# A change to a kernel

A Trainium2 kernel in Tile for eight cores. Each change is traced through the code before it is run; then its result is given, and at the end why.

## The reference

~~~python
import numpy as np
import jax
import jax.numpy as jnp
def _softmax(x, axis=-1):
    return jax.nn.softmax(x, axis=axis)
def _gelu(x):
    return jax.nn.gelu(x, approximate=True)
def _silu(x):
    return jax.nn.silu(x)
def _sigmoid(x):
    return jax.nn.sigmoid(x)
def _layernorm(x, axis=-1, eps=1e-05):
    m = jnp.mean(x, axis=axis, keepdims=True)
    v = jnp.var(x, axis=axis, keepdims=True)
    return (x - m) / jnp.sqrt(v + eps)
def _scatter_add(tgt, idx, src, axis=0):
    return tgt.at[idx].add(src)
def _segment_sum(src, seg, n):
    return jax.ops.segment_sum(src, seg, n)
kernel_name = 'mk_adj_resnorm_d1_adj_r2_546442'
def setup_float32(seed: int=0):
    np.random.seed(seed)
    _w = jnp.asarray
    def _rec_inputs():
        import jax
        import jax.numpy as jnp
        _gk = jax.random.key(0)
        x = 7.22e-05 + 1 * jax.random.normal(jax.random.fold_in(_gk, 1), (16, 512, 256), jnp.float32)
        _w = (1.0 + jnp.arange(512, dtype=jnp.float32)) ** (-0.5)
        _w = _w / _w.mean()
        _pij = jnp.clip(0.0078125 * _w[:, None] * _w[None, :], 0.0, 1.0)
        _a = jax.random.uniform(jax.random.fold_in(_gk, 2), (512, 512)) < _pij
        _a = jnp.logical_or(_a, jnp.swapaxes(_a, -1, -2))
        _a = jnp.logical_or(_a, jnp.eye(512, dtype=bool))
        _af = _a.astype(jnp.float32)
        _af = _af * jax.random.uniform(jax.random.fold_in(_gk, 3), (512, 512), jnp.float32, 0.05, 0.00390622)
        adj = _af
        return (x, adj)
    x, adj = _rec_inputs()
    def _L0_gnn_setup():
        import jax, jax.numpy as jnp
        import numpy as np
        B, N, D, T = (64, 128, 256, 3)
        def _lin(v, W, b):
            return jnp.einsum('...i,oi->...o', v, W) + b
        key = jax.random.key(0)
        ks = jax.random.split(key, 12)
        s2 = 1.0 / np.sqrt(2 * D)
        s1 = 1.0 / np.sqrt(D)
        return {'x': jax.random.normal(ks[0], (B, N, D), jnp.float32), 'in_mat': jax.random.uniform(ks[1], (N, N), jnp.float32) / N, 'out_mat': jax.random.uniform(ks[2], (N, N), jnp.float32) / N, 'w3_w': jax.random.normal(ks[3], (D, 2 * D), jnp.float32) * s2, 'w3_b': jnp.zeros((D,), jnp.float32), 'u3_w': jax.random.normal(ks[4], (D, D), jnp.float32) * s1, 'u3_b': jnp.zeros((D,), jnp.float32), 'w4_w': jax.random.normal(ks[5], (D, 2 * D), jnp.float32) * s2, 'w4_b': jnp.zeros((D,), jnp.float32), 'w5_w': jax.random.normal(ks[6], (D, 2 * D), jnp.float32) * s2, 'w5_b': jnp.zeros((D,), jnp.float32), 'u5_w': jax.random.normal(ks[7], (D, D), jnp.float32) * s1, 'u5_b': jnp.zeros((D,), jnp.float32)}
    _L0_gnn_all = _L0_gnn_setup()
    _L0_gnn_in = {k: v for k, v in _L0_gnn_all.items() if k in ('w3_w', 'w3_b', 'u3_w', 'u3_b', 'w4_w', 'w4_b', 'w5_w', 'w5_b', 'u5_w', 'u5_b')}
    del _L0_gnn_all
    return {'x': x, 'adj': adj, 'L0_gnn_w3_w': _L0_gnn_in['w3_w'], 'L0_gnn_w3_b': _L0_gnn_in['w3_b'], 'L0_gnn_u3_w': _L0_gnn_in['u3_w'], 'L0_gnn_u3_b': _L0_gnn_in['u3_b'], 'L0_gnn_w4_w': _L0_gnn_in['w4_w'], 'L0_gnn_w4_b': _L0_gnn_in['w4_b'], 'L0_gnn_w5_w': _L0_gnn_in['w5_w'], 'L0_gnn_w5_b': _L0_gnn_in['w5_b'], 'L0_gnn_u5_w': _L0_gnn_in['u5_w'], 'L0_gnn_u5_b': _L0_gnn_in['u5_b']}
def reference_float32(x, adj, L0_gnn_w3_w, L0_gnn_w3_b, L0_gnn_u3_w, L0_gnn_u3_b, L0_gnn_w4_w, L0_gnn_w4_b, L0_gnn_w5_w, L0_gnn_w5_b, L0_gnn_u5_w, L0_gnn_u5_b):
    import jax
    import jax.numpy as jnp
    def _L0_gnn_ref(x, in_mat, out_mat, w3_w, w3_b, u3_w, u3_b, w4_w, w4_b, w5_w, w5_b, u5_w, u5_b):
        import jax, jax.numpy as jnp
        import numpy as np
        B, N, D, T = (64, 128, 256, 3)
        def _lin(v, W, b):
            return jnp.einsum('...i,oi->...o', v, W) + b
        h = x
        for _ in range(T):
            a_in = jnp.einsum('nm,bmd->bnd', in_mat, h)
            a_out = jnp.einsum('nm,bmd->bnd', out_mat, h)
            av = jnp.concatenate([a_in, a_out], axis=-1)
            z = jax.nn.sigmoid(_lin(av, w3_w, w3_b) + _lin(h, u3_w, u3_b))
            r = jax.nn.sigmoid(_lin(av, w4_w, w4_b) + _lin(h, u3_w, u3_b))
            hv = jnp.tanh(_lin(av, w5_w, w5_b) + _lin(r * h, u5_w, u5_b))
            h = (1.0 - z) * h + z * hv
        return h
    x = _layernorm(x + _L0_gnn_ref(x, adj, adj, L0_gnn_w3_w, L0_gnn_w3_b, L0_gnn_u3_w, L0_gnn_u3_b, L0_gnn_w4_w, L0_gnn_w4_b, L0_gnn_w5_w, L0_gnn_w5_b, L0_gnn_u5_w, L0_gnn_u5_b), axis=-1)
    return x
_drawn_inputs = setup_float32
def setup_float32(seed=0):
    import zlib
    import numpy as np
    out = dict(_drawn_inputs(seed))
    spreads = {'L0_gnn_w3_b': (0.0, 0.46),
     'L0_gnn_u3_b': (0.0, 0.406),
     'L0_gnn_w4_b': (0.0, 0.8),
     'L0_gnn_w5_b': (0.0, 0.1),
     'L0_gnn_u5_b': (0.0, 0.1)}
    factors = {'L0_gnn_w3_w': 2.889, 'L0_gnn_w4_w': 7.03}
    for name, (base, spread) in spreads.items():
        noise = np.random.default_rng([zlib.crc32(name.encode()), seed]).standard_normal(out[name].shape)
        drawn = base * np.exp(spread * noise) if base else spread * noise
        out[name] = jnp.asarray(drawn.astype(out[name].dtype))
    for name, factor in factors.items():
        out[name] = (out[name] * factor).astype(out[name].dtype)
    return out
def setup_inputs():
    return {k: jnp.asarray(v).astype(jnp.bfloat16) for k, v in setup_float32(0).items()}
def reference(**inputs):
    out = reference_float32(**{k: v.astype(jnp.float32) for k, v in inputs.items()})
    return jax.tree.map(lambda v: v.astype(jnp.bfloat16), out)
~~~

## The kernel

This version passes the check below.

~~~python
from concourse import bass, mybir
from concourse.masks import make_identity
from concourse.replica_groups import get_cc_xor_peer_info
BF = mybir.dt.bfloat16
F32 = mybir.dt.float32
I32 = mybir.dt.int32
ACT = mybir.ActivationFunctionType
ALU = mybir.AluOpType
EPS = 1e-5
T = 3
GROUPS = [list(range(8))]
PIECES = [(b, t) for b in range(2) for t in range(4)]
NEAR_FAR = (2, 3, 4, 5, 6, 7)
ARRIVALS = [(ci, lo, hi) for ci in range(8) for lo, hi in ([(1, 3), (4, 7)] if ci in NEAR_FAR else [(1, 7)])]
def input_shard_spec():
    return {"x": (("core_a", "core_b", "hbm"), None, None)}
def kernel(tc, ins, outs):
    nc = tc.nc
    out = outs[0]
    x, adj = ins["x"], ins["adj"]
    with (
        tc.sbuf_pool(name="c", bufs=1) as c,
        tc.sbuf_pool(name="w", bufs=2) as w,
        tc.sbuf_pool(name="s", bufs=4) as s,
        tc.psum_pool(name="pa", bufs=2) as pa,
        tc.psum_pool(name="pr", bufs=2) as pr,
        tc.psum_pool(name="pv", bufs=2) as pv,
        tc.psum_pool(name="pt", bufs=2) as pt,
        tc.manual_schedule(engines={mybir.EngineType.PE, mybir.EngineType.DVE, mybir.EngineType.Activation, mybir.EngineType.Pool}),
    ):
        xt = [c.tile([128, 4, 256], BF, name=f"x{b}") for b in range(2)]
        xv = [x[b].rearrange("(t p) d -> p t d", t=4) for b in range(2)]
        adj_sb = c.tile([128, 4, 512], BF, name="adj_sb")
        adjv = adj.rearrange("(t p) m -> p t m", t=4)
        adjT = c.tile([128, 4, 512], BF, name="adjT")
        xT = [c.tile([128, 2, 512], BF, name=f"xT{b}") for b in range(2)]
        rawT = {n: c.tile([128, 4, 256], BF, name=f"raw_{n}") for n in ("w4", "w5")}
        raw_w3 = c.tile([128, 2, 512], BF, name="raw_w3")
        WT = {n: c.tile([128, 2, 256], BF, name=f"{n}T") for n in ("u3", "w4", "w5", "d", "u5")}
        def wT(dst, n):
            nc.sync.dma_start_transpose(out=dst[:], in_=ins[f"L0_gnn_{n}_w"][:, :])
        nc.sync.dma_start(out=adj_sb[:, 0:1, :], in_=adjv[:, 0:1, :])
        nc.scalar.dma_start(out=adj_sb[:, 1:2, :], in_=adjv[:, 1:2, :])
        nc.sync.dma_start(out=adj_sb[:, 2:3, :], in_=adjv[:, 2:3, :])
        nc.scalar.dma_start(out=adj_sb[:, 3:4, :], in_=adjv[:, 3:4, :])
        dummy = c.tile([128, 512], BF, name="dummy")
        nc.vector.memset(dummy[:], 0.0)
        warm = s.tile([128, 1], F32, name="warm")
        nc.scalar.activation(warm[:], dummy[:, 0:1], ACT.Sigmoid)
        nc.sync.dma_start(out=xt[0][:], in_=xv[0])
        nc.sync.dma_start_transpose(out=xT[0][:], in_=x[0, :, :])
        wT(WT["u3"], "u3")
        wT(rawT["w4"], "w4")
        wT(rawT["w5"], "w5")
        wT(WT["u5"], "u5")
        nc.sync.dma_start(out=xt[1][:], in_=xv[1])
        nc.sync.dma_start_transpose(out=xT[1][:], in_=x[1, :, :])
        ident = c.tile([128, 128], BF, name="ident")
        make_identity(nc, ident[:])
        brows = c.tile([128, 128], BF, name="brows")
        nc.gpsimd.memset(brows[:], 0.0)
        for i, n in enumerate(("w3", "u3", "w4", "w5", "u5")):
            nc.gpsimd.dma_start(out=brows[2 * i:2 * i + 2, :], in_=ins[f"L0_gnn_{n}_b"].rearrange("(o p) -> o p", p=128))
        nc.gpsimd.dma_start(out=raw_w3[:], in_=ins["L0_gnn_w3_w"].rearrange("(o p) k -> p o k", p=128))
        nident = c.tile([128, 128], BF, name="nident")
        nc.gpsimd.tensor_scalar(nident[:], ident[:], -1.0, None, ALU.mult)
        zero = c.tile([128, 1], F32, name="zero")
        nc.gpsimd.memset(zero[:], 0.0)
        mhalf = c.tile([128, 2], F32, name="mhalf")
        nc.gpsimd.memset(mhalf[:], -0.5)
        bias = c.tile([128, 3, 2], F32, name="bias")
        bcol = c.tile([128, 5, 2], F32, name="bcol")
        def bias_cols():
            ps = pt.tile([128, 128], BF, name="ps_t")
            nc.tensor.transpose(ps[:], brows[:], ident[:])
            nc.vector.tensor_copy(bcol[:], ps[:, 0:10].rearrange("p (i o) -> p i o", o=2))
            for i, (a, b) in enumerate(((0, 1), (2, 1), (3, 4))):
                nc.gpsimd.tensor_add(bias[:, i, :], bcol[:, a, :], bcol[:, b, :])
        brow = c.tile([128, 256], BF, name="brow")
        nc.gpsimd.memset(brow[:], 0.0)
        for i, n in enumerate(("w5", "u5")):
            nc.sync.dma_start(out=brow[i:i + 1, :], in_=ins[f"L0_gnn_{n}_b"].rearrange("(a d) -> a d", a=1))
        ones = c.tile([128, 128], BF, name="ones")
        nc.gpsimd.memset(ones[:], 1.0)
        recv = [c.tile([128, 8, 256], BF, name=f"recv{i}") for i in range(len(PIECES))]
        ybf = [t[:, 0, :] for t in recv]
        stats9 = [c.tile([128, 9], F32, name=f"stats{i}") for i in range(len(PIECES))]
        for n in (512, 512, 512, 512, 256):
            ps = pv.tile([128, n], F32, name="ps_v")
            nc.tensor.matmul(ps[:], dummy[:, 0:128], dummy[:, 0:n], start=True, stop=True)
        def evac(o, i, eng):
            if eng == "v":
                nc.vector.tensor_copy(o, i)
            else:
                nc.scalar.copy(o, i)
        for t in range(4):
            ps = (pt if t % 2 else pa).tile([128, 4, 128], BF, name="ps_t" if t % 2 else "ps_a")
            for k in range(4):
                nc.tensor.transpose(ps[:, k, :], adj_sb[:, t, k * 128:(k + 1) * 128], ident[:])
            evac(adjT[:, :, t * 128:(t + 1) * 128], ps[:], "vavv"[t])
        s_w3 = c.tile([128, 2, 256], BF, name="s_w3")
        hT = [xT[0], xT[1]]
        htok = [xt[0], xt[1]]
        def mm(ps, W, src, o, start=False, stop=False):
            for k in range(2):
                nc.tensor.matmul(ps[:], W[:, k, o * 128:(o + 1) * 128], src[k], start=start and k == 0, stop=stop and k == 1, skip_group_check=True)
        class Step:
            def __init__(self, b, cols):
                self.b, self.cols = b, cols
                self.n = n = cols.stop - cols.start
                self.h = [hT[b][:, k, cols] for k in range(2)]
                self.aT = w.tile([128, 2, n], BF, name=f"aT_{n}")
                self.r = w.tile([128, 2, n], BF, name=f"r_{n}")
                self.z = w.tile([128, 2, n], BF, name=f"z_{n}")
                self.v = w.tile([128, 2, n], BF, name=f"v_{n}")
                self.rh = w.tile([128, 2, n], BF, name=f"rh_{n}")
                self.new = w.tile([128, 2, n], BF, name=f"new{b}_{n}")
            def agg(self, d, width=512):
                ps = pa.tile([128, self.n], F32, name="ps_a")
                for j in range(0, 512, width):
                    for k in range(4):
                        nc.tensor.matmul(ps[:, j:j + width], htok[self.b][:, k, d * 128:(d + 1) * 128], adjT[:, k, j:j + width], start=j == k == 0, stop=k == 3, skip_group_check=True)
                evac(self.aT[:, d, :], ps[:], "a")
            def hu(self):
                self.a = [self.aT[:, k, :] for k in range(2)]
                self.R = [pr.tile([128, self.n], F32, name="ps_r") for _ in range(2)]
                for o in range(2):
                    mm(self.R[o], WT["u3"], self.h, o, start=True)
            def w4(self):
                for o in range(2):
                    mm(self.R[o], WT["w4"], self.a, o, stop=True)
                    nc.scalar.activation(self.r[:, o, :], self.R[o][:], ACT.Sigmoid, bias=bias[:, 1, o:o + 1])
            def reset(self):
                for o in range(2):
                    nc.vector.tensor_mul(self.rh[:, o, :], self.r[:, o, :], self.h[o])
            def gate_r(self):
                self.w4()
                self.reset()
            def gate_v(self):
                self.V = [pv.tile([128, self.n], F32, name="ps_v") for _ in range(2)]
                for o in range(2):
                    mm(self.V[o], WT["w5"], self.a, o, start=True)
            def gate_z(self):
                for o in range(2):
                    mm(self.R[o], WT["d"], self.a, o, stop=True)
                    nc.scalar.activation(self.z[:, o, :], self.R[o][:], ACT.Sigmoid, bias=bias[:, 0, o:o + 1])
                nc.vector.tensor_mul(self.r[:], self.z[:], hT[self.b][:, :, self.cols])
                nc.vector.tensor_sub(self.r[:], hT[self.b][:, :, self.cols], self.r[:])
            def cand(self):
                for o in range(2):
                    mm(self.V[o], WT["u5"], [self.rh[:, k, :] for k in range(2)], o, stop=True)
                    nc.scalar.activation(self.v[:, o, :], self.V[o][:], ACT.Tanh, bias=bias[:, 2, o:o + 1])
            def zv(self, o):
                nc.vector.tensor_mul(self.v[:, o, :], self.v[:, o, :], self.z[:, o, :])
            def state(self, o):
                nc.vector.tensor_add(self.new[:, o, :], self.v[:, o, :], self.r[:, o, :])
            def out_v(self):
                self.cand()
                for o in range(2):
                    self.zv(o)
                    self.state(o)
            def to_tok(self):
                ht = w.tile([128, 4, 256], BF, name=f"htok{self.b}")
                for o in range(2):
                    nc.sync.dma_start_transpose(out=ht[:, :, o * 128:(o + 1) * 128], in_=self.new[:, o, :])
                return ht
        class Norm:
            def tok(self, t, src, I=None, start=False, stop=False):
                for o in range(2):
                    nc.tensor.matmul(self.Y[t][:, o * 128:(o + 1) * 128], src[:, o, t * 128:(t + 1) * 128], (I or ident)[:], start=start and o == 0, stop=stop, skip_group_check=True)
            def stats(self, t):
                self.st[t] = stats9[self.ci + t]
                nc.vector.bn_stats(self.st[t][:, 0:6], self.Y[t])
            def aggr(self, t):
                nc.vector.bn_aggr(self.mv[:, t, :], self.st[t][:])
            def rstd(self, t):
                nc.gpsimd.tensor_tensor(self.rs[:, t:t + 1], self.mv[:, t, 1:2], mhalf[:, 0:1], ALU.pow)
            def sd(self, t):
                nc.scalar.activation(self.rs[:, t:t + 1], self.mv[:, t, 1:2], ACT.Sqrt, bias=zero[:])
            def inv(self, t):
                nc.vector.reciprocal(self.rs[:, t:t + 1], self.rs[:, t:t + 1])
            def neg(self, t):
                self.nm = s.tile([128, 1], F32, name="nm")
                nc.vector.scalar_tensor_tensor(self.nm[:], self.mv[:, t, 0:1], -1.0, self.rs[:, t:t + 1], ALU.mult, ALU.mult)
            def apply(self, t, engine):
                mv, rs, y, ps = self.mv[:, t, 0:1], self.rs[:, t:t + 1], ybf[self.ci + t], self.Y[t]
                if engine == "a":
                    nc.scalar.activation(y, ps, ACT.Identity, bias=self.nm[:], scale=rs)
                else:
                    nc.vector.tensor_scalar(y, ps, mv, rs, ALU.subtract, ALU.mult)
            def center(self, t):
                nc.vector.tensor_scalar(ybf[self.ci + t], self.Y[t], self.mv[:, t, 0:1], None, ALU.subtract)
            def scale(self, t):
                nc.vector.tensor_scalar(ybf[self.ci + t], ybf[self.ci + t], self.rs[:, t:t + 1], None, ALU.mult)
        class Last(Norm):
            def __init__(self, b, t0, nt, hx):
                self.b, self.nt, self.n = b, nt, nt * 128
                self.cols = slice(t0 * 128, (t0 + nt) * 128)
                self.ci = b * 4 + t0
                self.h = [hT[b][:, k, self.cols] for k in range(2)]
                self.hf = hT[b][:, :, self.cols]
                self.hx = hx
                for n in ("l_a", "l_r", "l_z", "l_v", "l_rh", "l_p"):
                    setattr(self, n[2:], w.tile([128, 2, self.n], BF, name=f"{n}{self.n}"))
                self.V, self.st, self.Y = [None] * 2, [None] * 2, [None] * 2
                self.mv = s.tile([128, 2, 2], F32, name="mv")
                self.rs = s.tile([128, 2], F32, name="rs")
            def agg(self, engines):
                if self.nt == 2:
                    P = [pa.tile([128, 256], F32, name="ps_a")[:] for _ in range(2)]
                else:
                    A = pa.tile([128, 2, 128], F32, name="ps_a")
                    P = [A[:, d, :] for d in range(2)]
                for d in range(2):
                    for k in range(4):
                        nc.tensor.matmul(P[d], htok[self.b][:, k, d * 128:(d + 1) * 128], adjT[:, k, self.cols], start=k == 0 and (self.nt == 2 or d == 0), stop=k == 3, skip_group_check=True)
                    if self.nt == 2:
                        evac(self.a[:, d, :], P[d], engines[d])
                if self.nt == 1:
                    evac(self.a[:], A[:], engines)
            def front(self):
                if self.nt == 2:
                    self.R = [pr.tile([128, 256], F32, name="ps_r")[:] for _ in range(2)]
                else:
                    R = pr.tile([128, 2, 128], F32, name="ps_r")
                    self.R = [R[:, o, :] for o in range(2)]
                for o in range(2):
                    for k in range(2):
                        nc.tensor.matmul(self.R[o], WT["u3"][:, k, o * 128:(o + 1) * 128], self.h[k], start=k == 0 and (self.nt == 2 or o == 0), stop=False, skip_group_check=True)
            def gate(self, os, W, dst, bi):
                for o in os:
                    for k in range(2):
                        nc.tensor.matmul(self.R[o], WT[W][:, k, o * 128:(o + 1) * 128], self.a[:, k, :], start=False, stop=k == 1, skip_group_check=True)
                for o in os:
                    nc.scalar.activation(dst[:, o, :], self.R[o], ACT.Sigmoid, bias=bias[:, bi, o:o + 1])
            def gate_r(self):
                for os in ([0], [1]) if self.nt == 2 else ([0, 1],):
                    self.gate(os, "w4", self.r, 1)
            def gate_z(self, *os):
                self.gate(os, "d", self.z, 0)
            def rhm(self, sl=slice(0, 2)):
                nc.vector.tensor_mul(self.rh[:, sl, :], self.r[:, sl, :], self.hf[:, sl, :])
            def gate_v(self, o):
                if o == 0:
                    self.V = pv.tile([128, 2, 256], F32, name="ps_v")
                mm(self.V[:, o, :], WT["w5"], [self.a[:, k, :] for k in range(2)], o, start=o == 0)
            def out_k(self, k):
                for o in range(2):
                    nc.tensor.matmul(self.V[:, o, :], WT["u5"][:, k, o * 128:(o + 1) * 128], self.rh[:, k, :], start=False, stop=k == 1, skip_group_check=True)
            def tanh(self):
                for o in range(2):
                    nc.scalar.activation(self.v[:, o, :], self.V[:, o, :], ACT.Tanh, bias=bias[:, 2, o:o + 1])
            def zv(self):
                nc.vector.tensor_sub(self.p[:], self.v[:], self.hf)
                nc.vector.tensor_mul(self.v[:], self.p[:], self.z[:])
            def residual(self):
                nc.vector.tensor_add(self.v[:], self.v[:], self.hx)
            def gate_vt(self, i):
                sl = slice(i * 128, i * 128 + 128)
                V = pv.tile([128, 2, 128], F32, name="ps_v")
                for o in range(2):
                    mm(V[:, o, :], WT["w5"], [self.a[:, k, sl] for k in range(2)], o, start=o == 0)
                    nc.tensor.matmul(V[:, o, :], brow[:, o * 128:(o + 1) * 128], ones[:], start=False, stop=False, skip_group_check=True)
                self.V[i] = V
            def out_vt(self, i):
                sl = slice(i * 128, i * 128 + 128)
                for o in range(2):
                    mm(self.V[i][:, o, :], WT["u5"], [self.rh[:, k, sl] for k in range(2)], o, stop=True)
                nc.scalar.activation(self.v[:, :, sl], self.V[i][:], ACT.Tanh)
            def zh(self):
                nc.vector.tensor_mul(self.p[:], self.z[:], self.hf)
            def hx_zh(self):
                nc.vector.tensor_sub(self.hx, self.hx, self.p[:])
            def zvt(self, i):
                sl = slice(i * 128, i * 128 + 128)
                nc.vector.tensor_mul(self.v[:, :, sl], self.v[:, :, sl], self.z[:, :, sl])
            def tok_s(self, t):
                self.Y[t] = pt.tile([128, 256], F32, name="ps_t")[:]
                self.tok(t, self.v, start=True, stop=True)
            def tok_x(self, t):
                pool, name = (pt, "ps_t") if self.nt == 2 else (pa, "ps_a")
                self.Y[t] = pool.tile([128, 256], F32, name=name)[:]
                self.tok(t, self.hx, start=True)
        def h_plus_x(b, t0, eng):
            hx = c.tile([128, 2, 256], BF, name=f"hx{b}{t0}")
            cols = slice(t0 * 128, t0 * 128 + 256)
            eng.tensor_add(hx[:], hT[b][:, :, cols], xT[b][:, :, cols])
            return hx
        def halves_sum(n):
            for o in range(2):
                sl = slice(o * 128, (o + 1) * 128)
                nc.vector.tensor_add(WT[n][:, :, sl], rawT[n][:, 0:2, sl], rawT[n][:, 2:4, sl])
        full = slice(0, 512)
        A = Step(0, full)
        A.agg(0, 128)
        bias_cols()
        A.agg(1)
        A.hu()
        nc.vector.tensor_add(s_w3[:], raw_w3[:, :, 0:256], raw_w3[:, :, 256:512])
        ps = pt.tile([128, 2, 256], BF, name="ps_t")
        for k in range(2):
            for o in range(2):
                nc.tensor.transpose(ps[:, k, o * 128:(o + 1) * 128], s_w3[:, o, k * 128:(k + 1) * 128], ident[:])
        halves_sum("w4")
        A.w4()
        halves_sum("w5")
        nc.vector.tensor_sub(WT["d"][:], ps[:], WT["w4"][:])
        A.reset()
        A.gate_v()
        A.gate_z()
        A.out_v()
        seq = [(1, i, full, None) for i in range(1)]
        for i in range(1, T - 1):
            seq += [(0, i, full, None), (1, i, full, None)]
        def finish(st):
            htok[st.b] = st.to_tok()
            hT[st.b] = st.new
        finish(A)
        for t in stats9:
            nc.gpsimd.memset(t[:, 6:8], 0.0)
            nc.gpsimd.memset(t[:, 8:9], 256 * EPS)
        for b, i, cols, _ in seq:
            S = Step(b, cols)
            S.agg(0)
            S.agg(1)
            S.hu()
            S.gate_r()
            S.gate_v()
            S.gate_z()
            if (b, i) != (1, T - 2):
                S.out_v()
                finish(S)
                if (b, i) == (0, T - 2):
                    hx00, hx02 = (h_plus_x(0, t0, nc.gpsimd) for t0 in (0, 2))
        S.cand()
        C0 = Last(0, 0, 2, hx00[:])
        C0.agg("aa")
        C0.front()
        C0.gate_r()
        S.zv(0)
        S.state(0)
        S.zv(1)
        C0.rhm(slice(0, 1))
        S.state(1)
        C0.rhm(slice(1, 2))
        finish(S)
        hx10 = h_plus_x(1, 0, nc.gpsimd)
        with tc.collective(replica_groups=GROUPS, shared_outs=[t[:, 1:8] for t in recv], sems=len(ARRIVALS)) as cc:
            ov = out.rearrange("(r b) (t p) d -> b t p r d", b=2, t=4)
            def send(*cis):
                for arm in tc.SwitchCoreId([mybir.EngineType.Pool]):
                    rank = arm.logical % 8
                    if rank:
                        peer = get_cc_xor_peer_info(arm.logical, rank, node_id_4=arm.node_id_4)
                        for ci in cis:
                            g = next(i for i, (cj, lo, hi) in enumerate(ARRIVALS) if cj == ci and lo <= rank <= hi)
                            cc.remote_dma(recv[ci][:, rank], ybf[ci], remote_sem=cc.sems[g], pid=peer.peer_pid, routing_id=peer.peer_routing_id, dma_engine_mask=peer.peer_dma_mask)
                    elif 0 in cis:
                        cc.wait_entry_barrier(synchronizes=[t[:, 1:8] for t in recv])
            def store(*cis):
                for arm in tc.SwitchCoreId([mybir.EngineType.Pool, mybir.EngineType.SP]):
                    if arm.logical % 8:
                        continue
                    inc = [bin(get_cc_xor_peer_info(arm.logical + r, r, node_id_4=arm.node_id_4).peer_dma_mask).count("1") if r else 0 for r in range(8)]
                    for i, (ci, lo, hi) in enumerate(ARRIVALS):
                        if ci not in cis:
                            continue
                        b, t = PIECES[ci]
                        cc.wait_inc(cc.sems[i], sum(inc[lo:hi + 1]), acquire=[recv[ci][:, lo:hi + 1]])
                        lo = lo if lo > 1 else 0
                        nc.sync.dma_start(out=ov[b, t, :, lo:hi + 1, :], in_=recv[ci][:, lo:hi + 1])
            C1, C2 = Last(0, 2, 2, hx02[:]), Last(1, 0, 2, hx10[:])
            def new_v(L, P=None):
                L.gate_v(0)
                L.gate_v(1)
                if P:
                    P.tok_s(0)
                    P.tok_s(1)
                L.gate_z(0)
                L.out_k(0)
                L.gate_z(1)
                L.out_k(1)
                L.tanh()
            hx12 = h_plus_x(1, 2, nc.vector)
            new_v(C0)
            C1.agg("va")
            C1.front()
            C0.zv()
            C0.residual()
            C1.gate_r()
            C1.rhm(slice(0, 1))
            C1.rhm(slice(1, 2))
            new_v(C1, C0)
            C0.stats(0)
            C0.aggr(0)
            C0.rstd(0)
            C0.stats(1)
            C0.aggr(1)
            C0.rstd(1)
            C0.apply(0, "v")
            C2.agg("va")
            C0.neg(1)
            C0.apply(1, "a")
            send(0)
            send(1)
            store(0, 1)
            C2.front()
            C1.zv()
            C1.tok_x(0)
            C2.gate_r()
            C1.tok(0, C1.v, stop=True)
            C1.tok_x(1)
            C1.tok(1, C1.v, stop=True)
            C2.gate_vt(0)
            C1.stats(0)
            C1.aggr(0)
            C1.rstd(0)
            C2.rhm()
            C1.stats(1)
            C1.neg(0)
            C1.aggr(1)
            C1.rstd(1)
            C2.gate_z(0)
            C2.gate_z(1)
            C2.gate_vt(1)
            C1.apply(0, "a")
            send(2)
            C2.zh()
            C2.hx_zh()
            C1.neg(1)
            C2.out_vt(0)
            C2.out_vt(1)
            D, E = (Last(1, 2 + i, 1, hx12[:, :, i * 128:(i + 1) * 128]) for i in range(2))
            D.agg("a")
            C1.apply(1, "a")
            E.agg("a")
            C2.zvt(0)
            C2.zvt(1)
            store(2, 3)
            send(3)
            C2.tok_x(0)
            C2.tok(0, C2.v, stop=True)
            for L in (D, E):
                L.front()
                L.gate_r()
            C2.tok_x(1)
            C2.tok(1, C2.v, stop=True)
            C2.stats(0)
            C2.aggr(0)
            C2.rstd(0)
            C2.center(0)
            D.rhm()
            C2.stats(1)
            C2.scale(0)
            C2.aggr(1)
            E.rhm()
            C2.rstd(1)
            send(4)
            D.gate_z(0, 1)
            D.gate_vt(0)
            D.out_vt(0)
            E.gate_z(0, 1)
            E.gate_vt(0)
            D.zh()
            D.zvt(0)
            C2.neg(1)
            C2.apply(1, "a")
            E.zh()
            store(4, 5)
            send(5)
            D.tok_x(0)
            D.tok(0, D.p, nident)
            D.tok(0, D.v, stop=True)
            E.out_vt(0)
            D.stats(0)
            D.aggr(0)
            D.rstd(0)
            E.tok_x(0)
            E.tok(0, E.p, nident)
            E.zvt(0)
            E.tok(0, E.v, stop=True)
            D.center(0)
            D.scale(0)
            E.stats(0)
            E.aggr(0)
            E.sd(0)
            E.center(0)
            E.inv(0)
            E.scale(0)
            store(6, 7)
            send(6, 7)
~~~

## The check

Each version is built for the chip and then run in the instruction-level simulator with its race detector on. The run must end, and the outputs must be finite and agree with the reference within bounds. A version can fail by a data race, a semaphore race, a deadlock, NaN or inf, wrong values, a read of memory that it has not written, or a refusal by the build. The simulator fills memory that was never written with NaN and refuses most reads of bytes that still belong to an earlier tile. Tile gives a tile its slot at its first write; tiles of one tag take their slots in the order in which the code first writes them, while other ready work may be reordered; a deadlock over slots is found when the kernel is built.

## Change 1, to the kernel above

~~~diff
--- before.py
+++ after.py
@@ -64,8 +64,6 @@
         nc.gpsimd.dma_start(out=raw_w3[:], in_=ins["L0_gnn_w3_w"].rearrange("(o p) k -> p o k", p=128))
         nident = c.tile([128, 128], BF, name="nident")
         nc.gpsimd.tensor_scalar(nident[:], ident[:], -1.0, None, ALU.mult)
-        zero = c.tile([128, 1], F32, name="zero")
-        nc.gpsimd.memset(zero[:], 0.0)
         mhalf = c.tile([128, 2], F32, name="mhalf")
         nc.gpsimd.memset(mhalf[:], -0.5)
         bias = c.tile([128, 3, 2], F32, name="bias")
@@ -175,10 +173,6 @@
                 nc.vector.bn_aggr(self.mv[:, t, :], self.st[t][:])
             def rstd(self, t):
                 nc.gpsimd.tensor_tensor(self.rs[:, t:t + 1], self.mv[:, t, 1:2], mhalf[:, 0:1], ALU.pow)
-            def sd(self, t):
-                nc.scalar.activation(self.rs[:, t:t + 1], self.mv[:, t, 1:2], ACT.Sqrt, bias=zero[:])
-            def inv(self, t):
-                nc.vector.reciprocal(self.rs[:, t:t + 1], self.rs[:, t:t + 1])
             def neg(self, t):
                 self.nm = s.tile([128, 1], F32, name="nm")
                 nc.vector.scalar_tensor_tensor(self.nm[:], self.mv[:, t, 0:1], -1.0, self.rs[:, t:t + 1], ALU.mult, ALU.mult)
@@ -192,6 +186,10 @@
                 nc.vector.tensor_scalar(ybf[self.ci + t], self.Y[t], self.mv[:, t, 0:1], None, ALU.subtract)
             def scale(self, t):
                 nc.vector.tensor_scalar(ybf[self.ci + t], ybf[self.ci + t], self.rs[:, t:t + 1], None, ALU.mult)
+            def center_neg(self, t):
+                nc.scalar.activation(ybf[self.ci + t], self.Y[t], ACT.Identity, bias=self.mv[:, t, 0:1], scale=-1.0)
+            def scale_neg(self, t):
+                nc.vector.tensor_scalar(ybf[self.ci + t], ybf[self.ci + t], self.rs[:, t:t + 1], -1.0, ALU.mult, ALU.mult)
         class Last(Norm):
             def __init__(self, b, t0, nt, hx):
                 self.b, self.nt, self.n = b, nt, nt * 128
@@ -479,13 +477,13 @@
             E.tok(0, E.p, nident)
             E.zvt(0)
             E.tok(0, E.v, stop=True)
-            D.center(0)
-            D.scale(0)
+            D.center_neg(0)
+            D.scale_neg(0)
+            send(6)
             E.stats(0)
             E.aggr(0)
-            E.sd(0)
+            E.rstd(0)
             E.center(0)
-            E.inv(0)
             E.scale(0)
             store(6, 7)
-            send(6, 7)
+            send(7)
~~~

### Trace

1. The diff, hunk by hunk.
 - Setup: the `zero` tile (`[128, 1]` F32, pool `c`) and its Pool memset go.
 - `Norm`: `sd` (ACT Sqrt) and `inv` (DVE reciprocal) go.
 - `Norm`: `center_neg` (ACT, PSUM `Y[t]` to `ybf`, bias `mv[:, t, 0:1]`, scale -1.0) and `scale_neg` (DVE, in place on `ybf`, by `rs` and by -1.0) are added.
 - Tail, D: `center`/`scale` become `center_neg`/`scale_neg` on `recv[6][:, 0]`, followed by `send(6)`.
 - Tail, E: `sd` and `inv` become `rstd(0)` on Pool, writing tag `rs`.
 - Tail: `send(6, 7)` after the store becomes `send(7)`. The remote semaphores are those of pieces 6 and 7.

2. Removed names. `zero` occurs only in `bias=zero[:]` inside `sd`. `sd` and `inv` are called only by E, and both calls go. No reader is left, and DVE and ACT lose only waits on their own removed instructions. This closes by the deleted lines.

3. Algebra of D. An ACTIVATE computes `func(scale * in + bias)` by the Trainium skill's ScalarE page. With Identity, scale -1 and bias mean, this is mean - Y. `scale_neg` then forms (mean - Y) * rs * (-1) = (Y - mean) * rs, the same as `center` plus `scale`. The intermediate in `ybf` is bf16, as `center` also left it. Negation costs no precision, so there is one rounding after centring and one after scaling, as before.

4. Legality of the operands. `center_neg` reads F32 PSUM `[128, 256]`, writes bf16 SBUF and takes a `[128, 1]` F32 SBUF bias with an immediate scale. ScalarE may read PSUM, and it takes scale and bias as immediates or per-partition pointers. `scale_neg` has one tensor stream, one pointer scalar and one fp32 immediate, both operators `mult`. Its input and output are the same `[128, 256]` bytes, not a shifted overlap, so the two-port split cannot read a value that another element has overwritten. All operands start at partition 0. Nothing here breaks a rule.

5. Who writes what D reads? `D.tok(0, D.v, stop=True)` completes `D.Y[0]`; `D.stats(0)` reads it; `D.aggr(0)` writes `D.mv[:, 0, :]`; `D.rstd(0)` writes `D.rs[:, 0:1]`. All of these stand before `D.center_neg(0)` in the code. Tile tracks the accesses: ACT waits for `aggr`, and DVE's `scale_neg` waits for ACT's write of `ybf[6]` and Pool's write of `rs`. Could `scale_neg` run ahead of ACT? It reads the bytes that `center_neg` writes, so it is a tracked read-after-write across engines. Closed.

6. PSUM banks. Pools `pa`, `pr`, `pv`, `pt` have two one-bank slots each, eight banks in all. The last first-writes of `ps_a` are D.agg, E.agg, D.Y, E.Y, so D.Y and E.Y sit in different slots. While ACT reads D.Y, PE may write E.Y and DVE may read E.Y: another bank. On D.Y itself, `D.stats` on DVE comes before the ACT read because `aggr` needs it and `center_neg` needs `aggr`. Does a later tile need D.Y's slot? E.Y takes the slot of E.agg, whose `evac` to `E.a` was on ACT long before. No further `ps_a` is written. Closed.

7. Slots of `mv` and `rs`, both `bufs=4`. Five objects use them: C0, C1, C2, D, E. First writes of `rs` run C0.rstd, C1.rstd, C2.rstd, D.rstd, and now E.rstd on Pool where ACT wrote before. E therefore reuses C0's slot. C0's readers are `C0.apply(0, "v")` on DVE, `C0.neg(1)` on DVE and `C0.apply(1, "a")` on ACT; all precede `send(0)`, which Pool issues long before E.rstd. `E.mv` reuses C0's `mv` with the same early readers. `D.mv` gains an ACT reader, but no sixth tile follows. Tag `nm` still has four tiles, as neither new method makes one.

8. E's value. Is `mv[:, 0, 1:2]` fit for `pow`? The memsets put zeros in columns 6:8 and `256 * EPS` in column 8 of every `stats9`, and `bn_aggr` takes all nine columns, so D and E have variance plus EPS alike. `stats9[7]` is included by `for t in stats9`. `mhalf` is -0.5, so `pow` gives 1/sqrt(var + EPS), equal to the removed Sqrt and reciprocal. The input is SBUF, so Pool may read it. `E.scale` on DVE reads `rs` after Pool's write.

9. Queue cycle. Pool now runs D.rstd, `send(6)`, E.rstd, `store(6, 7)`, `send(7)`.
 - `send(6)` waits for `D.scale_neg` on DVE, which waits for ACT `center_neg` and Pool `D.rstd`.
 - ACT's queue before `center_neg` ends with `E.out_vt`'s Tanh, which needs PE work standing in the code before it.
 - DVE before `scale_neg` has `E.zvt(0)`, which needs that Tanh.
 - PE's `E.tok(0, E.v, stop=True)` needs `E.zvt`, not D's normalisation.
 - E.rstd needs `E.aggr`, which follows `scale_neg` on DVE and needs nothing from Pool after `send(6)`.
 Every wait listed here points backwards in code order, so these waits form no cycle.

10. Rank 0's store. Could its Pool block in `store(6, 7)` before producing what it needs? `E.rstd` now stands on Pool before the store, and `E.scale` is on DVE. Had the order been reversed, own slot 0 of `recv[7]` would have hung behind the wait; as printed, it does not. The arrivals come from ranks 1 to 7, whose store arms do nothing by `if arm.logical % 8: continue`, and which issue `send(6)` and `send(7)` without needing rank 0 beyond the barrier already passed at `send(0)`.

11. Semaphore counts. For ci = 6, ranks 1 to 3 raise the semaphore of (6,1,3) and ranks 4 to 7 that of (6,4,7); ci = 7 has its own two. Each rank still sends each piece once: 6 in the new call, 7 in the last. The waits `sum(inc[lo:hi + 1])` are unchanged, and no semaphore serves two pieces, so an earlier send of 6 cannot satisfy a wait for 7. The send reads `ybf[6]` after `scale_neg`, and nothing rewrites that slot. In the rank 0 arm of `send(6)` the `elif 0 in cis` is false, as in `send(2)`.

12. Memory of the arriving slots. The new ACT write touches only `recv[6][:, 0, :]`; remote writes land at indices 1 to 7. They are disjoint. The first read of `ybf[6]` by `scale_neg` follows its full 256-column write.

13. Weighing. No step found a fault. The riskiest new access is the ACT read of D.Y and write of `ybf[6]`, followed in place by DVE and by the earlier `send(6)`; it closes because `scale_neg` reads what `center_neg` writes and the send reads what `scale_neg` writes. A remaining doubt is only the builder's handling of one more per-core switch, of a form already used singly. The forecast is a pass.

Verdict before the run: it passes the check (chance of passing: 92 in 100).

### Result

The version passed the check.

## Why change 1 passed

A near version gave wrong values:

~~~text
AssertionError: relative error 2.744954e-02 > 2e-2
assert 0.02744953755377984 < 0.02
~~~

From that version to this one:

~~~diff
--- before.py
+++ after.py
@@ -485,5 +485,5 @@
             E.rstd(0)
             E.center(0)
+            E.scale(0)
             store(6, 7)
-            E.scale(0)
             send(7)
~~~

The place where the change could most easily have broken is piece 7's own slot on core 0. `store(6, 7)` turns `lo` from 1 into 0, so its first DMA for piece 7 reads `recv[7][:, 0:4]`. Slot 0 there is `ybf[7]`, which `E.center(0)` and then `E.scale(0)` write. In the passing version `E.scale(0)` stands before `store(6, 7)`, so Tile makes the DMA wait for that write.

The deciding rule is a settled fact: `cc.wait_inc` only announces a count and executes nothing here. It holds this core's later accesses to `recv[ci][:, lo:hi + 1]`, and slot 0 is outside that range. Only code order gives the DMA a finished slot 0.

The near version moves `E.scale(0)` below the store. The scaling then becomes a later writer of bytes that the DMA reads. The DMA sends out centred, unscaled rows for core 0's piece, finite and raced by nothing, hence `relative error 2.744954e-02 > 2e-2`. The other cores send with `send(7)`, which follows the scaling in both versions, so likely only that one block is wrong.

For D, `D.scale_neg(0)` likewise precedes both `send(6)` and the store, and its factor -1.0 undoes the sign that `D.center_neg(0)` gives.

On a chip. No chip run of this version is shown, and a pass in the simulator leaves that open.

The trace in hindsight. The forecast was right. Step 10 came nearest: it saw that `E.scale` precedes the store and that slot 0 of `recv[7]` is at stake, but gave the wrong consequence.
- Step 10, false: "would have hung behind the wait". `cc.wait_inc` executes nothing, and the near run ended with finite wrong values from an unscaled slot.
- Step 7, false: "with the same early readers". `C0.apply(1, "a")` reads `nm` and `rs`, not `mv`; the readers of C0's `mv` are both `C0.rstd` calls, `C0.apply(0, "v")` and `C0.neg(1)`. All are still early.

Step 10's "barrier already passed" for ranks 1 to 7 rests on a guess: the printed `wait_entry_barrier` is in rank 0's arm only. The pass settles step 13's doubt about the extra switch.

To carry over. When the final writes of a buffer and a store of it are reordered in a Tile kernel with remote arrivals, check that every local write of the core's own slot stands in the code before the store's DMA. The `acquire=` range covers only the slots that arrive.
